# A change to a kernel

A Trainium2 kernel in raw Bass. Each change is traced through the code before it is run; then its result is given, and at the end why.

## The inputs

The reference program's inputs, by name, type and shape:

~~~text
x: float32 [4, 1024, 256]
ctx_768: float32 [4, 64, 192]
mask_BxS2_bk0: bool [4, 64]
L0_attn_W_charge: float32 [1, 256]
L0_attn_b_charge: float32 [1]
L0_attn_W_shell: float32 [64, 256]
L0_attn_b_shell: float32 [64]
L0_attn_omega: float32 [32, 64]
L0_attn_rff_bias: float32 [32]
L0_attn_W_combine: float32 [64, 320]
L0_attn_W_v: float32 [256, 256]
L0_attn_b_v: float32 [256]
L0_attn_W_out: float32 [256, 256]
L0_attn_b_out: float32 [256]
L0_attn_log_temp: float32 []
L0_xattn_W_q: float32 [256, 512]
L0_xattn_W_k: float32 [192, 512]
L0_xattn_W_v: float32 [192, 512]
L0_xattn_W_o: float32 [512, 256]
L0_xattn_b_o: float32 [256]
L0_ffn_Wr: float32 [256, 8]
L0_ffn_br: float32 [8]
L0_ffn_W1: float32 [8, 256, 1024]
L0_ffn_b1: float32 [8, 1024]
L0_ffn_W2: float32 [8, 1024, 256]
L0_ffn_b2: float32 [8, 256]
L1_attn_w_q: float32 [16, 64, 256]
L1_attn_w_k: float32 [16, 64, 256]
L1_attn_w_v: float32 [16, 64, 256]
L1_attn_w_o: float32 [256, 1024]
L1_xattn_Wq: float32 [256, 256]
L1_xattn_bq: float32 [256]
L1_xattn_Wkv: float32 [512, 192]
L1_xattn_bkv: float32 [512]
L1_xattn_Wo: float32 [256, 256]
L1_xattn_bo: float32 [256]
L1_ffn_w_gate: float32 [1024, 256]
L1_ffn_w_up: float32 [1024, 256]
L1_ffn_w_down: float32 [256, 1024]
~~~

## The kernel

This version passes the check below. Parts that the changes do not touch are left out, as marked.

~~~python
from contextlib import ExitStack
import math
import concourse.bass as bass
from concourse import mybir
P = 128
B, T, D = 4, 1024, 256
NT = T // P
DC = D // P
HALF = 512
CTX, CK = 192, 64
SHELL, RFF, ORDERS, COMB = 64, 32, 5, 64
FF = 1024
FC = FF // P
EXPERTS = 8
XH0, XD0 = 8, 64
XH1, XD1 = 16, 16
SD = 64
HP = 8
NPH = 6
NEG = -1.0e30
MASKED = -float(2.0 ** 127)
MAGIC = 12582912.0
TWO_PI_HI = 6.28125
TWO_PI_LO = 2.0 * math.pi - 6.28125
PI_BELOW = 3.1415925
EPS = 1e-5
# ... lines 27 to 33 left out
ALU = mybir.AluOpType
ACT = mybir.ActivationFunctionType
AX = mybir.AxisListType
def rows(ap):
    return ap.rearrange("(o n) -> o n", o=1).to_broadcast([P, ap.shape[0]])
def decoder_kernel(nc, a, out):
    ctx = ExitStack()
    with ctx:
        def sb(name, shape, dt=F32, stack=ctx):
            return stack.enter_context(nc.sbuf_tensor(name, shape, dt))
        def sem(name):
            return ctx.enter_context(nc.semaphore(name))
# ... lines 46 to 48 left out
        xTh = sb("xTh", [P, DC, T], F32R)
        xTl = sb("xTl", [P, DC, T], F32R)
        idf = sb("idf", [P, P])
        idb = sb("idb", [P, P], BF16)
        causal = sb("causal", [P, P], BF16)
# ... lines 54 to 89 left out
        wo = sb("wo", [P, HP, D])
# ... lines 91 to 102 left out
        sums = sb("sums", [P, 4])
        nmax = sb("nmax", [P, 4])
        rec = sb("rec", [P, 4])
        ps = ctx.enter_context(nc.psum_tensor("ps", [P, 8, HALF], F32))
        def arena(names_shapes):
            with ExitStack() as phase:
                made = {n: phase.enter_context(nc.sbuf_tensor(n, s, d)) for n, s, d in names_shapes}
            return made
        S = arena([
# ... lines 112 to 118 left out
        A = arena([
# ... lines 120 to 128 left out
        X = arena([
# ... lines 130 to 137 left out
        M = arena([
# ... lines 139 to 144 left out
        L = arena([
# ... lines 146 to 148 left out
            ("l_v", [P, 3, NT, P], BF16), ("l_vr", [P, NT, P], F32),
            ("l_pe", [P, 2, T], F32), ("l_pt", [P, 2, 2, T], F16), ("l_o", [P, NT, P], F32),
            ("l_oT", [P, HP, T], F32)])
        G = arena([
# ... lines 153 to 163 left out
        s_xu = sem("s_xu")
# ... lines 165 to 171 left out
        def mm3(pe, o, lh, ll, rh, rl, start, stop):
            pe.matmul(o, lh, rh, start=start, stop=False)
            pe.matmul(o, lh, rl, start=False, stop=False)
            return pe.matmul(o, ll, rh, start=False, stop=stop)
        def f32(ap):
            return ap.bitcast(F32)
# ... lines 178 to 191 left out
        NG = NT // 2
# ... lines 193 to 218 left out
        NTR = NPH - 1
        def ln_pe(pe, b, n):
            for g in range(NG):
                pe.wait_ge(s_xn, b * (NPH * NT) + n * NT + 2 * g + 2)
                if g >= 2:
                    pe.wait_ge(s_lo, b * (NTR * NG) + n * NG + g - 1)
                bank = ps[:, 6 + g % 2, :]
                for c in range(DC):
                    for t in range(2):
                        o = bank[:, c * 256 + t * P:c * 256 + (t + 1) * P]
                        tile = min(ln_order(n)[2 * g:2 * g + 2]) + t
                        last = pe.transpose(o, xn[:, tile, c * P:(c + 1) * P], idf[:])
                last.then_inc(s_tr, 1)
# ... lines 232 to 236 left out
        def ln_a(s, b, n):
            for g in range(NG):
                bank, cols = ln_group(n, g)
                s.wait_ge(s_tr, b * (NTR * NG) + n * NG + g + 1)
                s.copy(xTh[:, :, cols], bank).then_inc(s_hi, 1)
        def ln_lo(v, b, n):
            for g in range(NG):
                bank, cols = ln_group(n, g)
                v.wait_ge(s_hi, b * (NTR * NG) + n * NG + g + 1)
                v.tensor_tensor(xTl[:, :, cols], bank, f32(xTh[:, :, cols]), ALU.subtract).then_inc(s_lo, 1)
        def ln_done(b, n):
            return b * (NTR * NG) + n * NG + NG
# ... lines 249 to 254 left out
                self.s = {k: sem(f"{name}_{k}") for k in ("score", "soft", "max", "exp", "tp", "eva", "evv", "pv", "o", "rc", "p1", "p2")}
        def blocks(heads):
            return [(h, i) for h in range(heads) for i in range(NT - 1, -1, -1)]
        def banks_of(k):
            return ps[:, 2 * (k % 2):2 * (k % 2) + 2, :].rearrange("p a b -> p (a b)")
# ... lines 260 to 270 left out
        def att_pe(pe, at, bl, base, q, k1, k2, val, hooks={}):
# ... lines 272 to 342 left out
        def att_a(s, at, bl, base, src, hooks={}):
# ... lines 344 to 381 left out
        def att_v(v, at, bl, base, scale_rows, finish, hooks={}):
# ... lines 383 to 396 left out
                        v.tensor_tensor(at.pt_[:, k % 2, 1, here], turned_in(j, here), at.pt_[:, k % 2, 0, here], ALU.subtract).then_inc(at.s["p2"], 1)
# ... lines 398 to 441 left out
                    pe.wait_ge(a_sem["va"], b * 4 + g - 1)
# ... lines 443 to 459 left out
            pe.wait_ge(a_sem["va"], b * 4 + 4)
# ... lines 461 to 471 left out
            pe.wait_ge(a_sem["qs"], b * 2 + 2)
# ... lines 473 to 769 left out
        def x_g(g, cr, b, bias):
            q = cr.s
            g.wait_ge(s_xn, b * (NPH * NT) + (cr.n + 1) * NT)
            g.tensor_tensor(x[:], x[:], bias[:].unsqueeze(1).to_broadcast([P, NT, D]), ALU.add).then_inc(s_xb, 1)
            for t in range(NT):
                g.wait_ge(q["su"], b * NT + t + 1)
                if t >= 2:
                    g.wait_ge(q["tp"], b * NT + t - 1)
                g.tensor_tensor(X["c_pn"][:, t % 2, 0:cr.W].rearrange("p (h k) -> p h k", k=CK),
                                X["c_pe"][:, t % 2, 0:cr.W].rearrange("p (h k) -> p h k", k=CK),
                                X["c_re"][:, t % 2, 0:cr.h].unsqueeze(2).to_broadcast([P, cr.h, CK]), ALU.mult).then_inc(q["pn"], 1)
# ... lines 781 to 871 left out
        AT1 = Attention("at1", SD, L["l_pe"], L["l_pt"], "exp", True)
        bl1 = blocks(2)
        l_sem = {k: sem(f"l_{k}") for k in ("w", "wh", "wl", "q", "k", "qh", "kh", "ql", "kl", "dup", "v", "va", "vr", "v2", "v3", "ot", "oh", "wo")}
        LQ = [L["l_q0"], L["l_q1"]]
        LK1 = [L["l_k10"], L["l_k11"]]
        LK2 = [L["l_k20"], L["l_k21"]]
        NB1 = len(bl1)
        def own(h):
            return (slice(0, 64), slice(64, 128)) if h == 0 else (slice(64, 128), slice(0, 64))
        def qk_banks(m):
            return ps[:, 0:2, :] if m == 0 else ps[:, 2:4, :]
        def wide(ap):
            return ap.rearrange("p (a w) -> p a w", a=2)
        def l_proj(pe, n, m, b):
            for hf in range(2):
                cols = slice(hf * HALF, (hf + 1) * HALF)
                for c in range(DC):
                    last = mm3(pe, qk_banks(m)[:, hf, :], L["l_wh"][:, m, c, :], L["l_wl"][:, m, c, :], xTh[:, c, cols], xTl[:, c, cols],
                               c == 0, c == DC - 1)
            last.then_inc(l_sem["q" if m == 0 else "k"], 1)
        def l_values(pe, g):
            for t in range(4):
                tok = slice((4 * g + t) * P, (4 * g + t + 1) * P)
                for c in range(DC):
                    last = mm3(pe, ps[:, 5 - g, t * P:(t + 1) * P], xTh[:, c, tok], xTl[:, c, tok], L["l_wh"][:, 2, c, :],
                               L["l_wl"][:, 2, c, :], c == 0, c == DC - 1)
            last.then_inc(l_sem["v"], 1)
        def l_w_a(s, n):
            s.wait_ge(l_sem["w"], n * 16 + 16)
            s.copy(L["l_wh"][:], L["l_w"][:]).then_inc(l_sem["wh"], 1)
        def l_w_v(v, n):
            v.wait_ge(l_sem["wh"], n + 1)
            v.tensor_tensor(L["l_wl"][:], L["l_w"][:], f32(L["l_wh"][:]), ALU.subtract).then_inc(l_sem["wl"], 1)
        def l_q_a(s, n):
            s.wait_ge(l_sem["q"], n + 1)
            for h in range(2):
                mine, _ = own(h)
                s.activation(wide(LQ[h][mine, :]), qk_banks(0)[mine], ACT.Copy, scale=0.125).then_inc(l_sem["qh"], 1)
        def l_k_a(s, n):
            s.wait_ge(l_sem["k"], n + 1)
            for h in range(2):
                mine, _ = own(h)
                s.copy(wide(LK1[h][mine, :]), qk_banks(1)[mine]).then_inc(l_sem["kh"], 1)
        def l_q_v(v, n):
            for h in range(2):
                mine, other = own(h)
                v.wait_ge(l_sem["qh"], n * 2 + h + 1)
                v.scalar_tensor_tensor(out=wide(LQ[h][other, :]), in0=qk_banks(0)[mine], scalar=0.125, in1=wide(f32(LQ[h][mine, :])),
                                       op0=ALU.mult, op1=ALU.subtract).then_inc(l_sem["ql"], 1)
        def l_k_v(v, n):
            for h in range(2):
                mine, _ = own(h)
                v.wait_ge(l_sem["kh"], n * 2 + h + 1)
                v.tensor_tensor(wide(LK2[h][mine, :]), qk_banks(1)[mine], wide(f32(LK1[h][mine, :])), ALU.subtract).then_inc(l_sem["kl"], 1)
        def l_k_sp(sp, n):
            for h in range(2):
                mine, other = own(h)
                sp.wait_ge(l_sem["kl"], n * 2 + h + 1)
                sp.dma_start(f32(LK1[h][other, :]), f32(LK1[h][mine, :])).then_inc(l_sem["dup"], 16)
                sp.dma_start(f32(LK2[h][other, :]), f32(LK2[h][mine, :])).then_inc(l_sem["dup"], 16)
        def l_v_a(s, n, pair_before):
            for g in range(2):
                s.wait_ge(l_sem["v"], n * 2 + g + 1)
                if pair_before is not None:
                    s.wait_ge(AT1.s["pv"], pair_before)
                s.copy(L["l_v"][:, 0, 4 * g:4 * g + 4, :].rearrange("p t d -> p (t d)"), ps[:, 5 - g, :]).then_inc(l_sem["va"], 1)
        def l_v_v(v, n):
            for g in range(2):
                t4 = slice(4 * g, 4 * g + 4)
                v.wait_ge(l_sem["va"], n * 2 + g + 1)
                v.tensor_tensor(L["l_vr"][:, t4, :].rearrange("p t d -> p (t d)"), ps[:, 5 - g, :],
                                L["l_v"][:, 0, t4, :].rearrange("p t d -> p (t d)"), ALU.subtract).then_inc(l_sem["vr"], 1)
                v.wait_ge(l_sem["vr"], n * 2 + g + 1)
                v.tensor_copy(L["l_v"][:, 1, t4, :], L["l_vr"][:, t4, :]).then_inc(l_sem["v2"], 1)
        def l_v_g(g_, n):
            for g in range(2):
                t4 = slice(4 * g, 4 * g + 4)
                g_.wait_ge(l_sem["v2"], n * 2 + g + 1)
                g_.tensor_tensor(L["l_v"][:, 2, t4, :], L["l_vr"][:, t4, :], L["l_v"][:, 1, t4, :], ALU.subtract).then_inc(l_sem["v3"], 1)
        def l_pe_first(pe, b):
            n = b * HP
            pe.wait_ge(s_lo, ln_done(b, 3))
            pe.wait_ge(l_sem["wl"], n + 2)
            l_proj(pe, n, 0, b)
            l_proj(pe, n, 1, b)
            l_values(pe, 0)
            l_values(pe, 1)
        def l_pe_body(pe, it, b, more):
            pe.wait_ge(l_sem["ql"], it * 2 + 2)
            pe.wait_ge(l_sem["dup"], it * 64 + 64)
            def before_turn():
                pe.wait_ge(l_sem["vr"], it * 2 + 2)
            def before_pv():
                pe.wait_ge(l_sem["v3"], it * 2 + 2)
            def before_pv0():
                before_pv()
                pe.wait_ge(l_sem["oh"], it * 2 + 2)
            def next_q():
                pe.wait_ge(l_sem["wl"], it + 3)
                pe.wait_ge(AT1.s["exp"], it * NB1 + NB1 - 1)
                l_proj(pe, it + 1, 0, b)
            def next_kv():
                pe.wait_ge(AT1.s["exp"], it * NB1 + NB1)
                l_proj(pe, it + 1, 1, b)
                l_values(pe, 0)
            hooks = {("turn", 0): before_turn, ("pv", 0): before_pv0}
            if more:
                hooks["end", NB1 - 3] = next_q
                hooks["end", NB1 - 2] = next_kv
            att_pe(pe, AT1, bl1, it, lambda h: LQ[h], lambda h: LK1[h], lambda h: LK2[h],
                   lambda h, j, part: L["l_v"][:, part, j, h * SD:(h + 1) * SD], hooks)
            if more:
                l_values(pe, 1)
            pe.wait_ge(AT1.s["o"], it * NB1 + NB1)
            for g in range(2):
                for t in range(4):
                    last = pe.transpose(ps[:, 6 + g, t * P:(t + 1) * P], L["l_o"][:, 4 * g + t, :], idf[:])
                last.then_inc(l_sem["ot"], 1)
        def l_a_first(s, b):
            n = b * HP
            l_w_a(s, n)
            l_q_a(s, n)
            l_k_a(s, n)
            l_v_a(s, n, None)
        def l_a_body(s, it, hp, more):
            hooks = {}
            if more:
                hooks = {5: lambda: l_w_a(s, it + 1), NB1 - 3: lambda: l_q_a(s, it + 1), NB1 - 2: lambda: l_k_a(s, it + 1)}
            att_a(s, AT1, bl1, it, banks_of, hooks)
            if more:
                l_v_a(s, it + 1, it * NB1 + NB1)
            for g in range(2):
                s.wait_ge(l_sem["ot"], it * 2 + g + 1)
                s.copy(L["l_oT"][:, bass.ds(hp, 1), g * HALF:(g + 1) * HALF].rearrange("p o w -> p (o w)"),
                       ps[:, 6 + g, :]).then_inc(l_sem["oh"], 1)
        def l_v_first(v, b):
            n = b * HP
            l_w_v(v, n)
            l_q_v(v, n)
            l_k_v(v, n)
            l_v_v(v, n)
        def l_v_body(v, it, more):
            def plain(k, i, n_):
                return banks_of(k)[:, 0:n_]
            def finish(k, h, i, o, r):
                return v.tensor_scalar(L["l_o"][:, i, h * SD:(h + 1) * SD], o, r, None, ALU.mult)
            hooks = {}
            if more:
                hooks = {5: lambda: l_w_v(v, it + 1), NB1 - 3: lambda: l_q_v(v, it + 1), NB1 - 2: lambda: l_k_v(v, it + 1)}
            att_v(v, AT1, bl1, it, plain, finish, hooks)
            if more:
                l_v_v(v, it + 1)
        def l_pe_end(pe, b):
            pe.wait_ge(l_sem["oh"], b * 2 * HP + 2 * HP + 2)
            for t in range(NT):
                tok = slice(t * P, (t + 1) * P)
                if t >= 2:
                    pe.wait_ge(s_xu, b * (NPH * NT) + 3 * NT + t - 1)
                for c in range(HP):
                    last = pe.matmul(ps[:, 6 + t % 2, 0:D], L["l_oT"][:, c, tok], wo[:, c, :], start=c == 0, stop=c == HP - 1)
                last.then_inc(l_sem["wo"], 1)
        def l_v_end(v, b):
            for t in range(NT):
                v.wait_ge(l_sem["wo"], b * NT + t + 1)
                v.tensor_tensor(x[:, t, :], x[:, t, :], ps[:, 6 + t % 2, 0:D], ALU.add).then_inc(s_xu, 1)
                ln_step(v, b, 4, x, t)
# ... lines 1038 to 1047 left out
                last.then_inc(g_sem["tp"], 1)
# ... lines 1049 to 1119 left out
                s.wait_ge(g_sem["tp"], b * 2 + g + 1)
# ... lines 1121 to 1135 left out
        loads = [
# ... lines 1137 to 1143 left out
            (wo[:], a["l_wo"].rearrange("(c p) n -> p c n", p=P)),
# ... lines 1145 to 1179 left out
        GC = 20
# ... lines 1181 to 1199 left out
        SA = 9
# ... lines 1201 to 1242 left out
        SV = 5
# ... lines 1244 to 1254 left out
        def _(sp):
            for dst, src in loads:
                sp.dma_start(dst, src).then_inc(s_w, 16)
            sp.sem_inc(s_used, 1)
            sp.sem_inc(l_sem["wl"], 1)
            sp.sem_inc(l_sem["oh"], 2)
            with sp.Fori(0, B) as b:
                sp.wait_ge(s_used, b + 1)
                sp.dma_start(xin[:], a["x"][bass.ds(b, 1)].rearrange("o (t p) d -> p (o t) d", p=P)).then_inc(s_xin, 16)
                sp.dma_start(ctxT[:, 0, :], a["ctxT"][bass.ds(b, 1), 0:P].rearrange("o c k -> (o c) k")).then_inc(s_ctx, 16)
                sp.dma_start(ctxT[0:64, 1, :], a["ctxT"][bass.ds(b, 1), P:CTX].rearrange("o c k -> (o c) k")).then_inc(s_ctx, 16)
                sp.dma_start(mrow4[:], a["mask"][bass.ds(b, 1)]).then_inc(s_ctx, 16)
                m_sp(sp, b)
                with sp.Fori(0, HP) as hp:
                    sp.wait_ge(s_xu, b * (NPH * NT) + 3 * NT)
                    it = b * HP + hp
                    sp.wait_ge(l_sem["wl"], it + 1)
                    sp.dma_start(L["l_w"][:], a["l_w"][bass.ds(hp, 1)].rearrange("o p m c e -> p (o m) c e")).then_inc(l_sem["w"], 16)
                    l_k_sp(sp, it)
            sp.wait_ge(s_out, 16 * B + 16)
        @block.gpsimd
        def _(g):
            setup_g(g)
            g.wait_ge(s_sv, SV)
            g.sem_inc(s_out, 16)
            with g.Fori(0, B) as b:
                g.wait_ge(s_out, b * 16 + 16)
                g.wait_ge(s_xn, b * (NPH * NT) + NT)
                g.tensor_tensor(x[:], xin[:], bvo[:].unsqueeze(1).to_broadcast([P, NT, D]), ALU.add).then_inc(s_xb, 1)
                x_g(g, C0, b, x0_bo)
                m_g(g, b)
                with g.Fori(0, HP) as hp:
                    l_v_g(g, b * HP + hp)
                x_g(g, C1, b, x1_bo)
        @block.scalar
        def _(s):
            setup_a(s)
            s.wait_ge(s_sv, SV)
            with s.Fori(0, B) as b:
# ... lines 1294 to 1301 left out
                with s.Fori(0, HP - 1) as hp:
                    l_a_body(s, b * HP + hp, hp, True)
                l_a_body(s, b * HP + HP - 1, HP - 1, False)
# ... lines 1305 to 1311 left out
        def _(v):
            setup_v(v)
            with v.Fori(0, B) as b:
                ln_v(v, b, 0, xin)
                ln_lo(v, b, 0)
                a_v(v, b)
                x_v_prep(v, C0, b)
                ln_lo(v, b, 1)
                x_v(v, C0, b)
                m_v(v, b)
                ln_lo(v, b, 3)
                l_v_first(v, b)
                with v.Fori(0, HP - 1) as hp:
                    l_v_body(v, b * HP + hp, True)
                l_v_body(v, b * HP + HP - 1, False)
                l_v_end(v, b)
                x_v_prep(v, C1, b)
                ln_lo(v, b, 4)
                x_v(v, C1, b)
                g_v(v, b)
        @block.tensor
        def _(pe):
            setup_pe(pe)
            pe.wait_ge(s_sv, SV)
            with pe.Fori(0, B) as b:
                ln_pe(pe, b, 0)
                a_pe(pe, b)
                x_pe_prep(pe, C0, b)
                ln_pe(pe, b, 1)
                x_pe(pe, C0, b)
                m_pe(pe, b)
                ln_pe(pe, b, 3)
                l_pe_first(pe, b)
                with pe.Fori(0, HP - 1) as hp:
                    l_pe_body(pe, b * HP + hp, b, True)
                l_pe_body(pe, b * HP + HP - 1, b, False)
                l_pe_end(pe, b)
                x_pe_prep(pe, C1, b)
                ln_pe(pe, b, 4)
                x_pe(pe, C1, b)
                g_pe(pe, b)
def kernel(**inputs):
# ... lines 1354 to 1363 left out
    arrays = {
# ... lines 1365 to 1389 left out
        "l_wo": c(i["L1_attn_w_o"].T),
# ... lines 1391 to 1404 left out
    aps = {k: nc.dram_tensor(f"in_{k}", v.shape, mybir.dt.from_np(v.dtype), kind="ExternalInput").ap() for k, v in arrays.items()}
    out = nc.dram_tensor("out_x", (B, T, D), F32, kind="ExternalOutput").ap()
# ... lines 1407 to 1410 left out
~~~

## The check

Each version is built for the chip and then run in the instruction-level simulator with its race detector on. The run must end, and the outputs must be finite and agree with the reference within bounds. A version can fail by a data race, a semaphore race, a deadlock, NaN or inf, wrong values, a read of memory that it has not written, or a refusal by the build. The simulator fills memory that was never written with NaN and refuses most reads of bytes that still belong to an earlier tile. The race detector takes semaphore waits and drains, with what follows from them, as order. Queue order serves between TensorE's matmuls and transposes, except in the row-tile case below; on another engine it does not order a compute instruction's write after an earlier compute instruction's read, whatever the distance. It also counts as data races, when nothing orders them, two engines on one PSUM bank and 32-partition quadrant, reads included; two matmuls from different row tiles of one tiling mode into one bank and quadrant; and two Pool instructions in which different Q7 cores both read or both write the same 16 partitions, the cores being counted from each operand's start partition. A wait on an engine's compute instruction covers its earlier compute instructions. Most reads of SBUF or PSUM bytes last written under another tensor's name are refused, padding included.

## Change 1, to the kernel above

~~~diff
--- before.py
+++ after.py
@@ -87,7 +87,6 @@
         row01 = sb("row01", [P, 2])
         wr = sb("wr", [P, DC, EXPERTS])
         br = sb("br", [1, EXPERTS])
-        wo = sb("wo", [P, HP, D])
         wg_q = sb("wg_q", [P, DC, FF], BF16)
         wu_q = sb("wu_q", [P, DC, FF], BF16)
         wd_q = sb("wd_q", [P, FC, D], BF16)
@@ -103,6 +102,7 @@
         sums = sb("sums", [P, 4])
         nmax = sb("nmax", [P, 4])
         rec = sb("rec", [P, 4])
+        recs = sb("recs", [P, 2, NT])
         ps = ctx.enter_context(nc.psum_tensor("ps", [P, 8, HALF], F32))
         def arena(names_shapes):
             with ExitStack() as phase:
@@ -146,9 +146,10 @@
             ("l_w", [P, 3, DC, P], F32), ("l_wh", [P, 3, DC, P], F32R), ("l_wl", [P, 3, DC, P], F32R),
             ("l_q0", [P, T], F32R), ("l_q1", [P, T], F32R),
             ("l_k10", [P, T], F32R), ("l_k11", [P, T], F32R), ("l_k20", [P, T], F32R), ("l_k21", [P, T], F32R),
-            ("l_v", [P, 3, NT, P], BF16), ("l_vr", [P, NT, P], F32),
+            ("l_ks", [P, T], F32), ("l_qs", [P, T], F32), ("l_vs", [P, NT, P], F32),
+            ("l_v", [P, 3, NT, P], BF16), ("l_vr", [P, NT, SD], F32),
             ("l_pe", [P, 2, T], F32), ("l_pt", [P, 2, 2, T], F16), ("l_o", [P, NT, P], F32),
-            ("l_oT", [P, HP, T], F32)])
+            ("l_oT", [P, T], F32), ("l_wo", [P, D], F32)])
         G = arena([
             ("g_amx", [P, NT], F32), ("g_s", [P, NT], F32), ("g_inv", [P, NT], F32), ("g_ig", [P, NT], F32), ("g_iu", [P, NT], F32),
             ("g_t", [P, 2, D], F32), ("g_xq", [P, NT, D], BF16), ("g_xT", [P, DC, T], BF16),
@@ -869,172 +870,378 @@
             sp.dma_start(M["m_b1"][:], a["m_b1"][bass.ds(e, 1)].rearrange("o p f -> p (o f)")).then_inc(m_sem["w1"], 16)
             sp.dma_start(M["m_b2"][:], a["m_b2"][bass.ds(e, 1)].to_broadcast([P, D])).then_inc(m_sem["w1"], 16)
             sp.dma_start(M["m_w2"][:], a["m_w2"][bass.ds(e, 1)].rearrange("o (c p) f -> p (o c) f", p=P)).then_inc(m_sem["w2"], 16)
-        AT1 = Attention("at1", SD, L["l_pe"], L["l_pt"], "exp", True)
-        bl1 = blocks(2)
-        l_sem = {k: sem(f"l_{k}") for k in ("w", "wh", "wl", "q", "k", "qh", "kh", "ql", "kl", "dup", "v", "va", "vr", "v2", "v3", "ot", "oh", "wo")}
+        bl1 = [(h, i) for h in range(2) for i in range(NT - 1, -1, -1)]
+        NB1 = len(bl1)
+        l_sem = {k: sem(f"l_{k}") for k in (
+            "w", "wh", "wl",
+            "k", "ks", "kh", "kl", "dup",
+            "q", "qs", "qh", "ql",
+            "v", "vs", "v1", "vr", "v2", "v3",
+            "score", "max", "exp", "rc",
+            "tp", "p1", "p2", "pv",
+            "o", "ot", "oh",
+            "wod", "wo", "xo")}
+        q_ = l_sem
         LQ = [L["l_q0"], L["l_q1"]]
         LK1 = [L["l_k10"], L["l_k11"]]
         LK2 = [L["l_k20"], L["l_k21"]]
-        NB1 = len(bl1)
+        def banks_in(i):
+            return i // 4 + 1
+        def parts(k):
+            return sum(banks_in(bl1[j % NB1][1]) for j in range(k))
+        NP1 = parts(NB1)
         def own(h):
             return (slice(0, 64), slice(64, 128)) if h == 0 else (slice(64, 128), slice(0, 64))
-        def qk_banks(m):
-            return ps[:, 0:2, :] if m == 0 else ps[:, 2:4, :]
-        def wide(ap):
-            return ap.rearrange("p (a w) -> p a w", a=2)
-        def l_proj(pe, n, m, b):
-            for hf in range(2):
-                cols = slice(hf * HALF, (hf + 1) * HALF)
-                for c in range(DC):
-                    last = mm3(pe, qk_banks(m)[:, hf, :], L["l_wh"][:, m, c, :], L["l_wl"][:, m, c, :], xTh[:, c, cols], xTl[:, c, cols],
-                               c == 0, c == DC - 1)
-            last.then_inc(l_sem["q" if m == 0 else "k"], 1)
-        def l_values(pe, g):
+        def halves(hf):
+            return slice(hf * HALF, (hf + 1) * HALF)
+        def part_cols(i, j):
+            return slice(j * HALF, min((j + 1) * HALF, (i + 1) * P))
+        def l_proj(pe, m, hf, bank, done):
+            for c in range(DC):
+                last = mm3(pe, ps[:, bank, :], L["l_wh"][:, m, c, :], L["l_wl"][:, m, c, :], xTh[:, c, halves(hf)], xTl[:, c, halves(hf)],
+                           c == 0, c == DC - 1)
+            last.then_inc(done, 1)
+        def l_values(pe, g, bank):
             for t in range(4):
                 tok = slice((4 * g + t) * P, (4 * g + t + 1) * P)
                 for c in range(DC):
-                    last = mm3(pe, ps[:, 5 - g, t * P:(t + 1) * P], xTh[:, c, tok], xTl[:, c, tok], L["l_wh"][:, 2, c, :],
+                    last = mm3(pe, ps[:, bank, t * P:(t + 1) * P], xTh[:, c, tok], xTl[:, c, tok], L["l_wh"][:, 2, c, :],
                                L["l_wl"][:, 2, c, :], c == 0, c == DC - 1)
-            last.then_inc(l_sem["v"], 1)
-        def l_w_a(s, n):
-            s.wait_ge(l_sem["w"], n * 16 + 16)
-            s.copy(L["l_wh"][:], L["l_w"][:]).then_inc(l_sem["wh"], 1)
-        def l_w_v(v, n):
-            v.wait_ge(l_sem["wh"], n + 1)
-            v.tensor_tensor(L["l_wl"][:], L["l_w"][:], f32(L["l_wh"][:]), ALU.subtract).then_inc(l_sem["wl"], 1)
-        def l_q_a(s, n):
-            s.wait_ge(l_sem["q"], n + 1)
-            for h in range(2):
-                mine, _ = own(h)
-                s.activation(wide(LQ[h][mine, :]), qk_banks(0)[mine], ACT.Copy, scale=0.125).then_inc(l_sem["qh"], 1)
-        def l_k_a(s, n):
-            s.wait_ge(l_sem["k"], n + 1)
-            for h in range(2):
-                mine, _ = own(h)
-                s.copy(wide(LK1[h][mine, :]), qk_banks(1)[mine]).then_inc(l_sem["kh"], 1)
-        def l_q_v(v, n):
-            for h in range(2):
-                mine, other = own(h)
-                v.wait_ge(l_sem["qh"], n * 2 + h + 1)
-                v.scalar_tensor_tensor(out=wide(LQ[h][other, :]), in0=qk_banks(0)[mine], scalar=0.125, in1=wide(f32(LQ[h][mine, :])),
-                                       op0=ALU.mult, op1=ALU.subtract).then_inc(l_sem["ql"], 1)
-        def l_k_v(v, n):
-            for h in range(2):
-                mine, _ = own(h)
-                v.wait_ge(l_sem["kh"], n * 2 + h + 1)
-                v.tensor_tensor(wide(LK2[h][mine, :]), qk_banks(1)[mine], wide(f32(LK1[h][mine, :])), ALU.subtract).then_inc(l_sem["kl"], 1)
-        def l_k_sp(sp, n):
-            for h in range(2):
-                mine, other = own(h)
-                sp.wait_ge(l_sem["kl"], n * 2 + h + 1)
-                sp.dma_start(f32(LK1[h][other, :]), f32(LK1[h][mine, :])).then_inc(l_sem["dup"], 16)
-                sp.dma_start(f32(LK2[h][other, :]), f32(LK2[h][mine, :])).then_inc(l_sem["dup"], 16)
-        def l_v_a(s, n, pair_before):
-            for g in range(2):
-                s.wait_ge(l_sem["v"], n * 2 + g + 1)
-                if pair_before is not None:
-                    s.wait_ge(AT1.s["pv"], pair_before)
-                s.copy(L["l_v"][:, 0, 4 * g:4 * g + 4, :].rearrange("p t d -> p (t d)"), ps[:, 5 - g, :]).then_inc(l_sem["va"], 1)
-        def l_v_v(v, n):
-            for g in range(2):
-                t4 = slice(4 * g, 4 * g + 4)
-                v.wait_ge(l_sem["va"], n * 2 + g + 1)
-                v.tensor_tensor(L["l_vr"][:, t4, :].rearrange("p t d -> p (t d)"), ps[:, 5 - g, :],
-                                L["l_v"][:, 0, t4, :].rearrange("p t d -> p (t d)"), ALU.subtract).then_inc(l_sem["vr"], 1)
-                v.wait_ge(l_sem["vr"], n * 2 + g + 1)
-                v.tensor_copy(L["l_v"][:, 1, t4, :], L["l_vr"][:, t4, :]).then_inc(l_sem["v2"], 1)
-        def l_v_g(g_, n):
-            for g in range(2):
-                t4 = slice(4 * g, 4 * g + 4)
-                g_.wait_ge(l_sem["v2"], n * 2 + g + 1)
-                g_.tensor_tensor(L["l_v"][:, 2, t4, :], L["l_vr"][:, t4, :], L["l_v"][:, 1, t4, :], ALU.subtract).then_inc(l_sem["v3"], 1)
+            last.then_inc(q_["v"], 1)
+        def l_turn_o(pe, g, bank):
+            for t in range(4):
+                last = pe.transpose(ps[:, bank, t * P:(t + 1) * P], L["l_o"][:, 4 * g + t, :], idf[:])
+            last.then_inc(q_["ot"], 1)
+        def l_out(pe, g, bank):
+            for t in range(2):
+                tok = slice((2 * g + t) * P, (2 * g + t + 1) * P)
+                last = pe.matmul(ps[:, bank, t * D:(t + 1) * D], L["l_oT"][:, tok], L["l_wo"][:], start=True, stop=True)
+            last.then_inc(q_["wo"], 1)
+        def l_score(pe, it, k, first=False):
+            h, i = bl1[k % NB1]
+            n = (i + 1) * P
+            pair = it + k // NB1
+            if k % NB1 == 0 or k % NB1 == NT:
+                pe.wait_ge(q_["ql"], pair * 2 + h + 1)
+                pe.wait_ge(q_["dup"], pair * 64 + (h + 1) * 32)
+            if not (first and k < 2):
+                pe.wait_ge(q_["exp"], it * NB1 + k - 1)
+            s = banks_of(k)
+            for c0 in range(0, n, HALF):
+                c1 = min(n, c0 + HALF)
+                lhs = LQ[h][:, i * P:(i + 1) * P]
+                pe.matmul(s[:, c0:c1], lhs, LK1[h][:, c0:c1], start=True, stop=False)
+                pe.matmul(s[:, c0:c1], lhs, LK2[h][:, c0:c1], start=False, stop=c1 < n)
+            pe.matmul(s[:, n - P:n], idb[:], causal[:], start=False, stop=True).then_inc(q_["score"], 1)
+        def l_turn(pe, it, k, first=False):
+            _, i = bl1[k % NB1]
+            pe.wait_ge(q_["exp"], it * NB1 + k + 1)
+            for j in range(i + 1):
+                if j % 4 == 0 and not (first and k == 0) and j // 4 < banks_in(bl1[(k - 1) % NB1][1]):
+                    pe.wait_ge(q_["p2"], it * NP1 + parts(k - 1) + j // 4 + 1)
+                o = ps[:, 4 + j // 4, (j % 4) * P:(j % 4 + 1) * P]
+                last = pe.transpose(o, L["l_pe"][:, k % 2, j * P:(j + 1) * P], idf[:])
+                if j == i or j % 4 == 3:
+                    last.then_inc(q_["tp"], 1)
+        def l_pv(pe, it, k, first, more):
+            h, i = bl1[k]
+            if k == 0:
+                pe.wait_ge(q_["v3"], it * 2 + 1)
+                pe.wait_ge(q_["xo"], it * 4 - 3 if not first else it * 4 + 1)
+            if k == NT:
+                pe.wait_ge(q_["v3"], it * 2 + 2)
+                if more:
+                    pe.wait_ge(q_["qs"], it * 2 + 4)
+                else:
+                    pe.wait_ge(q_["oh"], it * 2)
+            pe.wait_ge(q_["p2"], it * NP1 + parts(k + 1))
+            o = ps[:, 6 + h, i * SD:(i + 1) * SD]
+            products = [(0, 0), (0, 1), (0, 2), (1, 0), (1, 1)]
+            for j in range(i + 1):
+                for n, (pp, vv) in enumerate(products):
+                    last = pe.matmul(o, L["l_pt"][:, k % 2, pp, j * P:(j + 1) * P], L["l_v"][:, vv, j, h * SD:(h + 1) * SD],
+                                     start=j == 0 and n == 0, stop=j == i and n == len(products) - 1)
+            last.then_inc(q_["pv"], 1)
         def l_pe_first(pe, b):
             n = b * HP
             pe.wait_ge(s_lo, ln_done(b, 3))
-            pe.wait_ge(l_sem["wl"], n + 2)
-            l_proj(pe, n, 0, b)
-            l_proj(pe, n, 1, b)
-            l_values(pe, 0)
-            l_values(pe, 1)
-        def l_pe_body(pe, it, b, more):
-            pe.wait_ge(l_sem["ql"], it * 2 + 2)
-            pe.wait_ge(l_sem["dup"], it * 64 + 64)
-            def before_turn():
-                pe.wait_ge(l_sem["vr"], it * 2 + 2)
-            def before_pv():
-                pe.wait_ge(l_sem["v3"], it * 2 + 2)
-            def before_pv0():
-                before_pv()
-                pe.wait_ge(l_sem["oh"], it * 2 + 2)
-            def next_q():
-                pe.wait_ge(l_sem["wl"], it + 3)
-                pe.wait_ge(AT1.s["exp"], it * NB1 + NB1 - 1)
-                l_proj(pe, it + 1, 0, b)
-            def next_kv():
-                pe.wait_ge(AT1.s["exp"], it * NB1 + NB1)
-                l_proj(pe, it + 1, 1, b)
-                l_values(pe, 0)
-            hooks = {("turn", 0): before_turn, ("pv", 0): before_pv0}
-            if more:
-                hooks["end", NB1 - 3] = next_q
-                hooks["end", NB1 - 2] = next_kv
-            att_pe(pe, AT1, bl1, it, lambda h: LQ[h], lambda h: LK1[h], lambda h: LK2[h],
-                   lambda h, j, part: L["l_v"][:, part, j, h * SD:(h + 1) * SD], hooks)
-            if more:
-                l_values(pe, 1)
-            pe.wait_ge(AT1.s["o"], it * NB1 + NB1)
+            pe.wait_ge(q_["wl"], n + 2)
+            for hf in range(2):
+                l_proj(pe, 1, hf, 2 + hf, q_["k"])
+            for hf in range(2):
+                l_proj(pe, 0, hf, 4 + hf, q_["q"])
             for g in range(2):
-                for t in range(4):
-                    last = pe.transpose(ps[:, 6 + g, t * P:(t + 1) * P], L["l_o"][:, 4 * g + t, :], idf[:])
-                last.then_inc(l_sem["ot"], 1)
+                l_values(pe, g, 6 + g)
+            for k in range(3):
+                l_score(pe, n, k, True)
+                if k == 1:
+                    l_turn(pe, n, 0, True)
+        def l_pe_body(pe, it, first, more):
+            for k in range(NB1):
+                if k + 1 < NB1 or more:
+                    l_turn(pe, it, k + 1)
+                l_pv(pe, it, k, first, more)
+                if k + 3 < NB1 or more:
+                    l_score(pe, it, k + 3)
+                if not first and k == 1:
+                    pe.wait_ge(q_["o"], it * 2)
+                    l_turn_o(pe, 0, 7)
+                if not first and k == 2:
+                    pe.wait_ge(q_["oh"], it * 2 - 1)
+                    l_turn_o(pe, 1, 7)
+                if more and k == 3:
+                    pe.wait_ge(q_["wl"], it + 3)
+                    if first:
+                        pe.wait_ge(q_["vs"], it * 2 + 2)
+                    else:
+                        pe.wait_ge(q_["oh"], it * 2)
+                    l_proj(pe, 1, 0, 7, q_["k"])
+                if more and k == 4:
+                    pe.wait_ge(q_["ks"], it * 2 + 3)
+                    l_proj(pe, 1, 1, 7, q_["k"])
+                if more and k == 5:
+                    pe.wait_ge(q_["ks"], it * 2 + 4)
+                    l_proj(pe, 0, 0, 7, q_["q"])
+                if more and k == 6:
+                    pe.wait_ge(q_["qs"], it * 2 + 3)
+                    l_proj(pe, 0, 1, 7, q_["q"])
+                if k == 9:
+                    pe.wait_ge(q_["o"], it * 2 + 1)
+                if more and k == 9:
+                    l_values(pe, 0, 6)
+                if more and k == 10:
+                    pe.wait_ge(q_["vs"], it * 2 + 3)
+                    l_values(pe, 1, 6)
+                if not first and k == 11:
+                    if more:
+                        pe.wait_ge(q_["vs"], it * 2 + 4)
+                    pe.wait_ge(q_["oh"], it * 2)
+                    pe.wait_ge(q_["wod"], it * 16)
+                if not first and 11 <= k < 15:
+                    if k > 11:
+                        pe.wait_ge(q_["xo"], it * 4 - 3 + k - 11)
+                    l_out(pe, k - 11, 6)
+        def l_pe_end(pe, b):
+            last_pair = b * HP + HP - 1
+            pe.wait_ge(q_["o"], last_pair * 2 + 2)
+            for g in range(2):
+                l_turn_o(pe, g, 7 - g)
+            pe.wait_ge(q_["wod"], last_pair * 16 + 16)
+            for g in range(4):
+                pe.wait_ge(q_["oh"], last_pair * 2 + 1 + g // 2)
+                l_out(pe, g, g)
+        def l_exp(s, it, k, first=False):
+            _, i = bl1[k % NB1]
+            n = (i + 1) * P
+            s.wait_ge(q_["max"], it * NB1 + k + 1)
+            if not (first and k < 2):
+                s.wait_ge(q_["tp"], it * NP1 + parts(k - 1))
+                s.wait_ge(q_["rc"], it * NB1 + k - 1)
+            s.activation(L["l_pe"][:, k % 2, 0:n], banks_of(k)[:, 0:n], ACT.Exp, bias=nmax[:, k % 2:k % 2 + 1],
+                         accum_out=sums[:, k % 2:k % 2 + 1]).then_inc(q_["exp"], 1)
+        def l_upper(s, it, k, first):
+            _, i = bl1[k]
+            if not (first and k < 2):
+                s.wait_ge(q_["pv"], it * NB1 + k - 1)
+            for j in range(banks_in(i)):
+                here = part_cols(i, j)
+                s.wait_ge(q_["tp"], it * NP1 + parts(k) + j + 1)
+                s.copy(L["l_pt"][:, k % 2, 0, here], ps[:, 4 + j, 0:here.stop - here.start]).then_inc(q_["p1"], 1)
+        def l_w_a(s, n):
+            s.wait_ge(q_["w"], n * 16 + 16)
+            s.copy(L["l_wh"][:], L["l_w"][:]).then_inc(q_["wh"], 1)
+        def l_key_upper(s, n, h):
+            mine, _ = own(h)
+            s.wait_ge(q_["ks"], n * 2 + 2)
+            s.copy(LK1[h][mine, :], L["l_ks"][mine, :]).then_inc(q_["kh"], 1)
+        def l_query_upper(s, n, h):
+            mine, _ = own(h)
+            s.wait_ge(q_["qs"], n * 2 + 2)
+            s.copy(LQ[h][mine, :], L["l_qs"][mine, :]).then_inc(q_["qh"], 1)
+        def l_value_upper(s, n, h):
+            s.wait_ge(q_["vs"], n * 2 + 2)
+            s.copy(L["l_v"][:, 0, :, h * SD:(h + 1) * SD], L["l_vs"][:, :, h * SD:(h + 1) * SD]).then_inc(q_["v1"], 1)
+        def l_stage(s, n, m, hf, bank):
+            made, staged = (("k", "ks"), ("q", "qs"), ("v", "vs"))[m]
+            s.wait_ge(q_[made], n * 2 + hf + 1)
+            if m == 0:
+                s.copy(L["l_ks"][:, halves(hf)], ps[:, bank, :]).then_inc(q_[staged], 1)
+            elif m == 1:
+                s.activation(L["l_qs"][:, halves(hf)], ps[:, bank, :], ACT.Copy, scale=0.125).then_inc(q_[staged], 1)
+            else:
+                s.copy(L["l_vs"][:, 4 * hf:4 * hf + 4, :].rearrange("p t d -> p (t d)"), ps[:, bank, :]).then_inc(q_[staged], 1)
         def l_a_first(s, b):
             n = b * HP
             l_w_a(s, n)
-            l_q_a(s, n)
-            l_k_a(s, n)
-            l_v_a(s, n, None)
-        def l_a_body(s, it, hp, more):
-            hooks = {}
-            if more:
-                hooks = {5: lambda: l_w_a(s, it + 1), NB1 - 3: lambda: l_q_a(s, it + 1), NB1 - 2: lambda: l_k_a(s, it + 1)}
-            att_a(s, AT1, bl1, it, banks_of, hooks)
-            if more:
-                l_v_a(s, it + 1, it * NB1 + NB1)
+            for m in range(3):
+                for hf in range(2):
+                    l_stage(s, n, m, hf, 2 + 2 * m + hf)
+                if m == 0:
+                    l_key_upper(s, n, 0)
+                if m == 1:
+                    l_query_upper(s, n, 0)
+            l_value_upper(s, n, 0)
+            l_exp(s, n, 0, True)
+            l_key_upper(s, n, 1)
+            l_query_upper(s, n, 1)
+        def l_copy_o(s, pair, g, bank):
+            s.wait_ge(q_["ot"], pair * 2 + g + 1)
+            s.copy(L["l_oT"][:, halves(g)], ps[:, bank, :]).then_inc(q_["oh"], 1)
+        def l_a_body(s, it, hp, first, more):
+            for k in range(NB1):
+                l_upper(s, it, k, first)
+                if k + 1 < NB1 or more:
+                    l_exp(s, it, k + 1, first)
+                if k == 0:
+                    if not first:
+                        s.wait_ge(q_["pv"], it * NB1)
+                    l_value_upper(s, it, 1)
+                if not first and k == 2:
+                    s.wait_ge(q_["ot"], it * 2 - 1)
+                    s.wait_ge(q_["xo"], it * 4 - 3)
+                    s.copy(L["l_oT"][:, halves(0)], ps[:, 7, :]).then_inc(q_["oh"], 1)
+                if not first and k == 3:
+                    s.wait_ge(q_["ot"], it * 2)
+                    s.copy(L["l_oT"][:, halves(1)], ps[:, 7, :]).then_inc(q_["oh"], 1)
+                if more and k == 1:
+                    s.wait_ge(q_["v"], it * 2 + 2)
+                    l_w_a(s, it + 1)
+                if more and k == 4:
+                    s.wait_ge(q_["kl"], it * 2 + 2)
+                    l_stage(s, it + 1, 0, 0, 7)
+                if more and k == 5:
+                    l_stage(s, it + 1, 0, 1, 7)
+                if more and k == 6:
+                    s.wait_ge(q_["score"], it * NB1 + NT)
+                    l_key_upper(s, it + 1, 0)
+                    s.wait_ge(q_["ql"], it * 2 + 2)
+                    l_stage(s, it + 1, 1, 0, 7)
+                if more and k == 7:
+                    l_stage(s, it + 1, 1, 1, 7)
+                if more and k == 8:
+                    l_query_upper(s, it + 1, 0)
+                if more and k == 10:
+                    s.wait_ge(q_["v3"], it * 2 + 2)
+                    l_stage(s, it + 1, 2, 0, 6)
+                if more and k == 11:
+                    l_stage(s, it + 1, 2, 1, 6)
+                    s.wait_ge(q_["pv"], it * NB1 + NT)
+                    l_value_upper(s, it + 1, 0)
+                if more and k == 13:
+                    s.wait_ge(q_["score"], it * NB1 + NB1)
+                    l_key_upper(s, it + 1, 1)
+                if more and k == 14:
+                    l_query_upper(s, it + 1, 1)
+                if k == 15:
+                    s.wait_ge(q_["xo"], it * 4 + 1)
+                    s.dma_start(L["l_wo"][:], a["l_wo"][bass.ds(hp, 1)].rearrange("o p d -> p (o d)")).then_inc(q_["wod"], 16)
+        def l_a_end(s, b):
+            last_pair = b * HP + HP - 1
             for g in range(2):
-                s.wait_ge(l_sem["ot"], it * 2 + g + 1)
-                s.copy(L["l_oT"][:, bass.ds(hp, 1), g * HALF:(g + 1) * HALF].rearrange("p o w -> p (o w)"),
-                       ps[:, 6 + g, :]).then_inc(l_sem["oh"], 1)
+                l_copy_o(s, last_pair, g, 7 - g)
+        def l_max(v, it, k, first=False):
+            _, i = bl1[k % NB1]
+            v.wait_ge(q_["score"], it * NB1 + k + 1)
+            if not (first and k < 2):
+                v.wait_ge(q_["exp"], it * NB1 + k - 1)
+            v.tensor_reduce(nmax[:, k % 2:k % 2 + 1], banks_of(k)[:, 0:(i + 1) * P], AX.X, ALU.max, negate=True).then_inc(q_["max"], 1)
+        def l_lower(v, it, k):
+            _, i = bl1[k]
+            for j in range(banks_in(i)):
+                here = part_cols(i, j)
+                v.wait_ge(q_["p1"], it * NP1 + parts(k) + j + 1)
+                v.tensor_tensor(L["l_pt"][:, k % 2, 1, here], ps[:, 4 + j, 0:here.stop - here.start],
+                                L["l_pt"][:, k % 2, 0, here], ALU.subtract).then_inc(q_["p2"], 1)
+        def l_inverse(v, it, k, first):
+            h, i = bl1[k]
+            v.wait_ge(q_["exp"], it * NB1 + k + 1)
+            if k % NT == 0 and not first:
+                v.wait_ge(q_["o"], it * 2 - 1 + h)
+            v.reciprocal(recs[:, h, i:i + 1], sums[:, k % 2:k % 2 + 1]).then_inc(q_["rc"], 1)
+        def l_finish(v, pair, h):
+            v.wait_ge(q_["rc"], pair * NB1 + (h + 1) * NT)
+            v.wait_ge(q_["pv"], pair * NB1 + (h + 1) * NT)
+            v.tensor_tensor(L["l_o"][:, :, h * SD:(h + 1) * SD], ps[:, 6 + h, :].rearrange("p (i d) -> p i d", d=SD),
+                            recs[:, h, :].unsqueeze(2).to_broadcast([P, NT, SD]), ALU.mult).then_inc(q_["o"], 1)
+        def l_w_v(v, n):
+            v.wait_ge(q_["wh"], n + 1)
+            v.tensor_tensor(L["l_wl"][:], L["l_w"][:], f32(L["l_wh"][:]), ALU.subtract).then_inc(q_["wl"], 1)
+        def l_query_lower(v, n, h):
+            mine, other = own(h)
+            v.wait_ge(q_["qh"], n * 2 + h + 1)
+            v.tensor_tensor(LQ[h][other, :], L["l_qs"][mine, :], f32(LQ[h][mine, :]), ALU.subtract).then_inc(q_["ql"], 1)
         def l_v_first(v, b):
             n = b * HP
             l_w_v(v, n)
-            l_q_v(v, n)
-            l_k_v(v, n)
-            l_v_v(v, n)
-        def l_v_body(v, it, more):
-            def plain(k, i, n_):
-                return banks_of(k)[:, 0:n_]
-            def finish(k, h, i, o, r):
-                return v.tensor_scalar(L["l_o"][:, i, h * SD:(h + 1) * SD], o, r, None, ALU.mult)
-            hooks = {}
+            l_query_lower(v, n, 0)
+            l_max(v, n, 0, True)
+            l_max(v, n, 1, True)
+            l_query_lower(v, n, 1)
+        def l_v_body(v, it, first, more):
+            for k in range(NB1):
+                l_lower(v, it, k)
+                l_inverse(v, it, k, first)
+                if k + 2 < NB1 or more:
+                    l_max(v, it, k + 2)
+                if not first and k == 0:
+                    l_finish(v, it - 1, 1)
+                if more and k == 1:
+                    l_w_v(v, it + 1)
+                if k == 8:
+                    l_finish(v, it, 0)
+                if more and k == 9:
+                    l_query_lower(v, it + 1, 0)
+                if not first and k >= 12:
+                    g = k - 12
+                    v.wait_ge(q_["wo"], it * 4 - 3 + g)
+                    v.tensor_tensor(x[:, 2 * g:2 * g + 2, :].rearrange("p t d -> p (t d)"), x[:, 2 * g:2 * g + 2, :].rearrange("p t d -> p (t d)"),
+                                    ps[:, 6, :], ALU.add).then_inc(q_["xo"], 1)
+                if more and k == 15:
+                    l_query_lower(v, it + 1, 1)
+        def l_v_end(v, b):
+            last_pair = b * HP + HP - 1
+            l_finish(v, last_pair, 1)
+            for t in range(NT):
+                v.wait_ge(q_["wo"], last_pair * 4 + t // 2 + 1)
+                v.tensor_tensor(x[:, t, :], x[:, t, :], ps[:, t // 2, (t % 2) * D:(t % 2 + 1) * D], ALU.add).then_inc(s_xu, 1)
+                ln_step(v, b, 4, x, t)
+            v.sem_inc(q_["xo"], 4)
+        def l_key_lower(g, n, h):
+            mine, _ = own(h)
+            g.wait_ge(q_["kh"], n * 2 + h + 1)
+            if h == 1:
+                g.wait_ge(q_["v3"], n * 2 + 1)
+            g.tensor_tensor(LK2[h][mine, :], L["l_ks"][mine, :], f32(LK1[h][mine, :]), ALU.subtract).then_inc(q_["kl"], 1)
+        def l_value_lower(g, n, h):
+            cols = slice(h * SD, (h + 1) * SD)
+            g.wait_ge(q_["v1"], n * 2 + h + 1)
+            if h == 1:
+                g.wait_ge(q_["kl"], n * 2 + 2)
+            g.tensor_tensor(L["l_vr"][:], L["l_vs"][:, :, cols], L["l_v"][:, 0, :, cols], ALU.subtract).then_inc(q_["vr"], 1)
+            g.tensor_tensor(L["l_v"][:, 1, :, cols], L["l_vs"][:, :, cols], L["l_v"][:, 0, :, cols], ALU.subtract).then_inc(q_["v2"], 1)
+            g.wait_ge(q_["vr"], n * 2 + h + 1)
+            g.wait_ge(q_["v2"], n * 2 + h + 1)
+            g.tensor_tensor(L["l_v"][:, 2, :, cols], L["l_vr"][:], L["l_v"][:, 1, :, cols], ALU.subtract).then_inc(q_["v3"], 1)
+        def l_g_first(g, b):
+            l_key_lower(g, b * HP, 0)
+            l_value_lower(g, b * HP, 0)
+            l_key_lower(g, b * HP, 1)
+        def l_g_body(g, it, more):
+            l_value_lower(g, it, 1)
             if more:
-                hooks = {5: lambda: l_w_v(v, it + 1), NB1 - 3: lambda: l_q_v(v, it + 1), NB1 - 2: lambda: l_k_v(v, it + 1)}
-            att_v(v, AT1, bl1, it, plain, finish, hooks)
-            if more:
-                l_v_v(v, it + 1)
-        def l_pe_end(pe, b):
-            pe.wait_ge(l_sem["oh"], b * 2 * HP + 2 * HP + 2)
-            for t in range(NT):
-                tok = slice(t * P, (t + 1) * P)
-                if t >= 2:
-                    pe.wait_ge(s_xu, b * (NPH * NT) + 3 * NT + t - 1)
-                for c in range(HP):
-                    last = pe.matmul(ps[:, 6 + t % 2, 0:D], L["l_oT"][:, c, tok], wo[:, c, :], start=c == 0, stop=c == HP - 1)
-                last.then_inc(l_sem["wo"], 1)
-        def l_v_end(v, b):
-            for t in range(NT):
-                v.wait_ge(l_sem["wo"], b * NT + t + 1)
-                v.tensor_tensor(x[:, t, :], x[:, t, :], ps[:, 6 + t % 2, 0:D], ALU.add).then_inc(s_xu, 1)
-                ln_step(v, b, 4, x, t)
+                l_key_lower(g, it + 1, 0)
+                l_value_lower(g, it + 1, 0)
+                l_key_lower(g, it + 1, 1)
+        def l_sp_body(sp, b, hp):
+            it = b * HP + hp
+            sp.wait_ge(s_xu, b * (NPH * NT) + 3 * NT)
+            sp.wait_ge(q_["wl"], it + 1)
+            sp.dma_start(L["l_w"][:], a["l_w"][bass.ds(hp, 1)].rearrange("o p m c e -> p (o m) c e")).then_inc(q_["w"], 16)
+            for h in range(2):
+                mine, other = own(h)
+                sp.wait_ge(q_["kl"], it * 2 + h + 1)
+                sp.dma_start(f32(LK1[h][other, :]), f32(LK1[h][mine, :])).then_inc(q_["dup"], 16)
+                sp.dma_start(f32(LK2[h][other, :]), f32(LK2[h][mine, :])).then_inc(q_["dup"], 16)
         g_sem = {k: sem(f"g_{k}") for k in ("xq", "tp", "xT", "gt", "up", "si", "gh", "h", "hq", "ht", "hT", "dn")}
         def psb(bank):
             return ps[:, bank, :].bitcast(BF16)
@@ -1141,7 +1348,6 @@
             (S["s_g"][:].rearrange("p (c n) -> p c n", c=DC), a["g_wg"].rearrange("(c p) n -> p c n", p=P)),
             (S["s_u"][:].rearrange("p (c n) -> p c n", c=DC), a["g_wu"].rearrange("(c p) n -> p c n", p=P)),
             (S["s_d"][:].rearrange("p (c n) -> p c n", c=FC), a["g_wd"].rearrange("(c p) n -> p c n", p=P)),
-            (wo[:], a["l_wo"].rearrange("(c p) n -> p c n", p=P)),
             (x0_wq[:], a["x0_wq"].rearrange("(c p) n -> p c n", p=P)), (x0_wk[:, 0, :], a["x0_wk"][0:P]), (x0_wk[0:64, 1, :], a["x0_wk"][P:CTX]),
             (x0_wv[:, 0, :], a["x0_wv"][0:P]), (x0_wv[0:64, 1, :], a["x0_wv"][P:CTX]),
             (x0_wo[:], a["x0_wo"].rearrange("(c p) n -> p c n", p=P)), (x0_bo[:], rows(a["x0_bo"])),
@@ -1257,7 +1463,7 @@
                 sp.dma_start(dst, src).then_inc(s_w, 16)
             sp.sem_inc(s_used, 1)
             sp.sem_inc(l_sem["wl"], 1)
-            sp.sem_inc(l_sem["oh"], 2)
+            sp.sem_inc(l_sem["xo"], 1)
             with sp.Fori(0, B) as b:
                 sp.wait_ge(s_used, b + 1)
                 sp.dma_start(xin[:], a["x"][bass.ds(b, 1)].rearrange("o (t p) d -> p (o t) d", p=P)).then_inc(s_xin, 16)
@@ -1266,11 +1472,7 @@
                 sp.dma_start(mrow4[:], a["mask"][bass.ds(b, 1)]).then_inc(s_ctx, 16)
                 m_sp(sp, b)
                 with sp.Fori(0, HP) as hp:
-                    sp.wait_ge(s_xu, b * (NPH * NT) + 3 * NT)
-                    it = b * HP + hp
-                    sp.wait_ge(l_sem["wl"], it + 1)
-                    sp.dma_start(L["l_w"][:], a["l_w"][bass.ds(hp, 1)].rearrange("o p m c e -> p (o m) c e")).then_inc(l_sem["w"], 16)
-                    l_k_sp(sp, it)
+                    l_sp_body(sp, b, hp)
             sp.wait_ge(s_out, 16 * B + 16)
         @block.gpsimd
         def _(g):
@@ -1283,8 +1485,10 @@
                 g.tensor_tensor(x[:], xin[:], bvo[:].unsqueeze(1).to_broadcast([P, NT, D]), ALU.add).then_inc(s_xb, 1)
                 x_g(g, C0, b, x0_bo)
                 m_g(g, b)
-                with g.Fori(0, HP) as hp:
-                    l_v_g(g, b * HP + hp)
+                l_g_first(g, b)
+                with g.Fori(0, HP - 1) as hp:
+                    l_g_body(g, b * HP + hp, True)
+                l_g_body(g, b * HP + HP - 1, False)
                 x_g(g, C1, b, x1_bo)
         @block.scalar
         def _(s):
@@ -1299,9 +1503,11 @@
                 m_a(s, b)
                 ln_a(s, b, 3)
                 l_a_first(s, b)
-                with s.Fori(0, HP - 1) as hp:
-                    l_a_body(s, b * HP + hp, hp, True)
-                l_a_body(s, b * HP + HP - 1, HP - 1, False)
+                l_a_body(s, b * HP, 0, True, True)
+                with s.Fori(1, HP - 1) as hp:
+                    l_a_body(s, b * HP + hp, hp, False, True)
+                l_a_body(s, b * HP + HP - 1, HP - 1, False, False)
+                l_a_end(s, b)
                 x_a_prep(s, C1, b)
                 ln_a(s, b, 4)
                 x_a(s, C1, b)
@@ -1321,9 +1527,10 @@
                 m_v(v, b)
                 ln_lo(v, b, 3)
                 l_v_first(v, b)
-                with v.Fori(0, HP - 1) as hp:
-                    l_v_body(v, b * HP + hp, True)
-                l_v_body(v, b * HP + HP - 1, False)
+                l_v_body(v, b * HP, True, True)
+                with v.Fori(1, HP - 1) as hp:
+                    l_v_body(v, b * HP + hp, False, True)
+                l_v_body(v, b * HP + HP - 1, False, False)
                 l_v_end(v, b)
                 x_v_prep(v, C1, b)
                 ln_lo(v, b, 4)
@@ -1342,9 +1549,10 @@
                 m_pe(pe, b)
                 ln_pe(pe, b, 3)
                 l_pe_first(pe, b)
-                with pe.Fori(0, HP - 1) as hp:
-                    l_pe_body(pe, b * HP + hp, b, True)
-                l_pe_body(pe, b * HP + HP - 1, b, False)
+                l_pe_body(pe, b * HP, True, True)
+                with pe.Fori(1, HP - 1) as hp:
+                    l_pe_body(pe, b * HP + hp, False, True)
+                l_pe_body(pe, b * HP + HP - 1, False, False)
                 l_pe_end(pe, b)
                 x_pe_prep(pe, C1, b)
                 ln_pe(pe, b, 4)
@@ -1387,7 +1595,7 @@
         "m_w2": c(i[lf + "W2"]),
         "m_b2": c(i[lf + "b2"]),
         "l_w": c(qkv.transpose(1, 4, 0, 3, 2)),
-        "l_wo": c(i["L1_attn_w_o"].T),
+        "l_wo": c(i["L1_attn_w_o"].T).reshape(HP, P, D),
         "x1_wq": c(i[kx + "Wq"]),
         "x1_bq": c(i[kx + "bq"].reshape(DC, P).T),
         "x1_wk": c(wkv[:, 0].reshape(D, CTX).T),
~~~

### Trace

1. Hunks in order.
- Buffers: resident `wo` goes and `recs` [P,2,NT] comes. Arena L gains `l_ks`, `l_qs`, `l_vs` and `l_wo`, and shrinks `l_vr` and `l_oT`.
- The L1 attention is written out by hand. Scores use banks 0-3, turns 4-5, PV 6 (h0) and 7 (h1), with the bodies' projections and output products fitted into 6/7.
- New semaphores are `ks`, `qs`, `vs`, `v1`, `tp`, `p1`, `p2`, `wod`, `xo` and others. `dup` is now waited per head, and `kl` moves to Pool.
- SP seeds `xo` with 1 instead of `oh` with 2, and uses `l_sp_body`.
- The Act, V and PE loops peel pair 0. `l_wo` is reshaped to (8,128,256).

2. Space: `wo` frees 8 KiB and `l_oT` falls from 32 KiB to 4 KiB. The three staging buffers add 12 KiB and `l_wo` 1 KiB. L shrinks, so no sum is needed.

3. Start of a batch. PE projects k into banks 2,3, q into 4,5 and v into 6,7. Score 1 writes banks 2,3. Are they drained? It follows score 0's wait `ql >= n*2+1`, which needs `qh`, then `qs >= n*2+2`, queued after both `ks` copies whose results the `qs` wait covers. Turn 0 in 4,5 is covered by the same wait. PV 0 waits `v3`, hence `v1`, hence `vs >= n*2+2`. The banks close.

4. Bank 7 in body `it`. PV h1 of the former pair is read by `l_finish(it-1,1)`, and PE waits `o >= it*2` at k=1. Transpose 0, then `oh >= it*2-1`, transpose 1, then `oh >= it*2`, then k halves under `ks` it*2+3 and +4, q halves under `qs` it*2+3 and +4. PV 8 waits `qs >= it*2+4`. In the first body `vs >= it*2+2` stands in for `oh`. Each user waits on the last reader.

5. Bank 6: PV h0 ends at k=7, `l_finish(it,0)` makes `o` it*2+1, and PE waits for it at k=9. The value halves wait `vs` it*2+3 and +4. Output products after the first wait `xo >= it*4-3+k-11`. The next PV 0 waits `xo` it*4-3 in its own numbering. The seed is 1, bodies 1-7 add 28 and `l_v_end` adds 4, giving 33 at it=8; the first body there asks 8*4+1=33. The counts agree.

6. `oh` without its seed: body `it` raises it from it*2-2 to it*2, and `l_a_end` brings it to 16 per batch. PE's end waits are 15 and 16 for b=0. `wod` is 16 per body: body `it` needs it*16 for pair it-1, and the end needs 7*16+16. The `l_wo` overwrite at k=15 waits `xo >= it*4+1`, after the last add. These close.

7. Turns and scores. `parts` gives 12 per head, `NP1`=24. At k=8, i=7 follows i=0: bank 4 waits `p2` for k=7, which covers bank 5's earlier copies. `l_exp` waits `tp` and `rc` to k-1, `l_upper` waits `pv` to k-1, and `l_max` waits `exp` to k-1. Two-slot reuse of `l_pe`, `l_pt`, `sums` and `nmax` is ordered.

8. Pool. `LK2[1][64:128]` starts at partition 64, so core 0 serves 64-79, while value instructions give those to core 4. The Trainium skill's GPSIMD Engine Reference says consecutive Pool instructions are no barrier between cores. `if h == 1: g.wait_ge(q_["v3"], n*2+1)` and `g.wait_ge(q_["kl"], n*2+2)` stand on either side. `l_vr` is rewritten for it+1 after `v1`, whose Act copy follows `v3 >= it*2+2`. Closed.

9. `dup`. SP issues two DMAs for h0, waits only `kl >= it*2+2`, then issues two for h1. PE waits `it*64+32` for h0 and `it*64+64` for h1. The old code had one wait, at it*64+64. Can h1's increments meet the h0 wait? For the first pair: `kl` 2 needs `kh` 2, and Act issues `l_key_upper(s, n, 1)` after `l_exp(s, n, 0, True)`, which needs `max` 1, hence score 0, hence PE past the 32 wait. Ordered there.

10. Pair 1, made in body 0. h0's upper copy comes at Act k=6, and its two DMAs go out after `kl` 3. h1's upper copy comes at Act k=13 after `score >= 16`, that is score 15, which PE issues at its k=12. PE's wait `dup >= 64+32` sits in `l_score(16)` at PE k=13. Act k=13 also needs `max` 15, `tp` up to turn 13 and `rc` 14, and all stem from PE steps before that wait. Pool's `l_key_lower(1,1)` asks `kh` 4 and `v3` 3; `v3` 3 comes from Act k=11. SP never waits on `dup`. So h1's DMAs of pair 1 are not ordered after PE's wait for 96, nor after h0's completion.

11. Then 96 can be made of 64 and a mix of increments in which some of h1's stand in for h0's, with part of an h0 copy still landing. The Trainium skill's page DMA: Bandwidth & Descriptors warns of exactly this: with transfers in flight sharing one semaphore, a later one's increments fill the earlier one's count, and completion is not FIFO per issuing engine.

12. Is the 64 wait sound? For pair 0, h1 it is in `l_score(8)` at PE k=5. Pair 1's h0 DMAs need `kl` 3, hence `kh` 3 from Act k=6. That copy waits `ks` 4 (PE k=4) and `score >= 8` (score 7, PE k=4). The Act work before it needs turn 6, issued at PE k=5 ahead of score 8. Nothing there requires score 8's wait to have passed. Whether pair 1's h0 increments may meet the wait for 64 is left open here. If they may, this is the earlier of the two, in body 0.

13. Deadlock: the `xo` wait at Act k=15 needs V's add at k=15. That needs `l_out(3)` at PE k=14 and score 17 with `exp` 16, already issued at Act k=14. No cycle appears. `x_pe_prep` is left out, so whether it respects V's reads of banks 0-3 in `l_v_end` cannot be told.

14. The `dup` wait at 96 in the first batch can be met by different DMA increments, because only `kl` separates h0's DMAs from h1's. The missing order exists on every schedule, though a wrong value needs a late DMA. The forecast is a semaphore race on `dup`, first in body 0.

Verdict before the run: it fails with a semaphore race (chance of passing: 7 in 100).

### Result

The version failed with a semaphore race.

~~~text
SemaphoreRace: SP (I-174) increments semaphore 217:l_dup from 96 to 112 and is not ordered after PE (I-5972)'s wait for it >= 96, which can be met by SP (I-169) (incremented it to 80), SP (I-170) (incremented it to 96) and also by SP (I-170) (incremented it to 96) and this update: on hardware the wait may pass after either.
~~~

## Trying a fix

Steps 9 to 12 found it: SP I-174 takes `dup` from 96 to 112 beside I-170's 96, against PE I-5972's wait. Each head's pair must land before SP issues the next. SP waits cover 64 and 96 alike, without another semaphore.

~~~diff
--- before.py
+++ after.py
@@ -1243,4 +1243,5 @@
                 sp.dma_start(f32(LK1[h][other, :]), f32(LK1[h][mine, :])).then_inc(q_["dup"], 16)
                 sp.dma_start(f32(LK2[h][other, :]), f32(LK2[h][mine, :])).then_inc(q_["dup"], 16)
+                sp.wait_ge(q_["dup"], it * 64 + (h + 1) * 32)
         g_sem = {k: sem(f"g_{k}") for k in ("xq", "tp", "xT", "gt", "up", "si", "gh", "h", "hq", "ht", "hT", "dn")}
         def psb(bank):
~~~

After each head SP waits for every `dup` increment issued so far, so later increments come after those that PE's waits for `it * 64 + 32` and `+ 64` counted. The totals stay at 64 per pair. The new waits need only issued DMAs, so they should close no cycle. The remaining risk is a hidden fault, likely `x_pe_prep` against the final adds in banks 0-3, whose lines are left out; the printed order otherwise closes. Chance of passing: 80 in 100.

The patched version passed the check.

The run confirms that the wait for 96 no longer races and that the counts and waits still let the kernel end; it was not run on a chip. The patch cures the fault. "Each head's pair must land" is too strong: one semaphore per head would also serve. It gives up the overlap of the two heads' copies, and holds the next `l_w` load behind head 1's copies, which that load does not need.

## Why change 1 failed

The deciding rule is in the message and in the Trainium skill's DMA: Bandwidth & Descriptors: in-flight transfers sharing a semaphore can fill each other's count. A chip could be harmed too, since score 16 could read a stale half of `LK1[0]` or `LK2[0]`. The old kernel had one wait, `it * 64 + 64`, for all four copies, before the next pair's key projection.

The trace in hindsight. The forecast was right, and for the real cause. Steps 10 and 11 decided it.

Step 10 is false in "and `rc` 14": `l_exp(14)` waits `rc` at `it * NB1 + k - 1`, which is 13 in body 0. The conclusion stands. Step 5 is false in "The value halves wait `vs` it*2+3 and +4": the first half waits only `o` at `it * 2 + 1`, the second waits `vs` it*2+3, and +4 stands before the first output product. Step 4's list has the same shift: the first k half waits `oh` (`vs` in the first body), the second `ks` it*2+3, the first q half `ks` it*2+4 and the second `qs` it*2+3. Each wait still covers the last reader of its bank, so both conclusions hold.

Step 12's race on the wait for 64, "the earlier of the two", is not what the message names. The message excludes it: I-169 and I-170 had raised `dup` to 80 and 96, and PE had gone on from its wait for 64 to the one for 96, with no report; the patched version orders those increments as well, since SP waits for each head's total before it goes on. Step 13's doubt about `x_pe_prep` rests on left-out lines; the pass answers it only for the simulator.

To carry over. When one wait for a group of DMA copies is split into earlier partial waits on the same semaphore, check that each later copy's issue is ordered after the partial wait it could help to meet, or after the increments which that wait counts; otherwise add that order, as the patch did, or give the groups separate semaphores.
